# A change to a kernel

A Trainium2 kernel in Tile. Each change is traced through the code before it is run; then its result is given, and at the end why.

## The inputs

From the reference program:

~~~python
kernel_name = 'mk_seq_postln_d2_jaxref_r4_7ae0bc'
~~~

The reference program's inputs, by name, type and shape:

~~~text
L0_attn_x: float32 [2, 1024, 512]
L0_attn_cos: float32 [1024, 32]
L0_attn_sin: float32 [1024, 32]
L0_attn_Wq: float32 [512, 512]
L0_attn_Wk: float32 [512, 512]
L0_attn_Wv: float32 [512, 512]
L0_attn_Wo: float32 [512, 512]
L0_ffn_gate_up_packed: int32 [2816, 64]
L0_ffn_gate_up_scales: float16 [4, 2816]
L0_ffn_down_packed: int32 [512, 176]
L0_ffn_down_scales: float16 [11, 512]
L1_attn_Wq: float32 [32, 512]
L1_attn_Wk: float32 [32, 512]
L1_attn_Wog: float32 [512, 512]
L1_attn_Wig: float32 [512, 512]
L1_attn_Wo: float32 [512, 512]
L1_attn_g_norm_w: float32 [512]
L1_ffn_router_weight: float32 [512]
L1_ffn_router_bias: float32 [1]
L1_ffn_w1: float32 [512, 2048]
L1_ffn_b1: float32 [2048]
L1_ffn_w2: float32 [2048, 512]
L1_ffn_b2: float32 [512]
~~~

## The kernel

This version passes the check below.

~~~python
from contextlib import ExitStack
import numpy as np
import concourse.bass as bass
import concourse.tile as tile
from concourse import mybir
from concourse._compat import with_exitstack
F32 = mybir.dt.float32
F32R = mybir.dt.float32r
F16 = mybir.dt.float16
BF16 = mybir.dt.bfloat16
I32 = mybir.dt.int32
AF = mybir.ActivationFunctionType
ALU = mybir.AluOpType
AX = mybir.AxisListType
PSUM = bass.MemoryType.PSUM
DRAM = bass.MemoryType.DRAM
P = 128
B, T, C = 2, 1024, 512
NB = 4
KC = C // P
I_FF = 1408
NI = I_FF // P
DFF = 2048
NF = DFF // P
TOPK = 512
CH = 64
FG = 2 * NI
CODE = -(1 << 31) + 0x0E000000
UNIT = 2.0**14
def _constants():
    t = np.arange(P)
    tt, ii = t[:, None], t[None, :]
    same = (tt // CH) == (ii // CH)
    mid = (ii // CH) * CH + CH // 2 - 1
    e1 = np.where(same & (tt > mid) & (tt <= ii), 1.0, 0.0)
    e1 -= np.where(same & (tt > ii) & (tt <= mid), 1.0, 0.0)
    e2 = np.where(ii < CH, (tt > ii) & (tt < CH), (tt >= CH) & (tt <= ii)) * 1.0
    e3 = (tt <= ii) * 1.0
    parts = {
        "ident": np.eye(P),
        "cm": -np.concatenate([e1, -e1, e2, e3], axis=1),
        "suf": -1.0 * (tt > ii),
        "caus": same & (tt <= ii),
        "tril": ii < tt,
        "heads": np.concatenate([(tt // 32) == (ii // 32), (tt // 32) == np.arange(4)[None, :]], axis=1),
        "one": np.ones((P, 1)),
        "eps5": np.full((P, 1), 1e-5),
        "eps6": np.full((P, 1), 1e-6),
        "eps5q": np.full((P, 1), 1e-5 / 4),
    }
    at, n = {}, 0
    for name, a in parts.items():
        at[name] = (n, a.shape[1])
        n += a.shape[1]
    table = np.concatenate([np.asarray(a, np.float32) for a in parts.values()], axis=1)
    shift = (28 - 4 * (t % 8)).astype(np.int32)[:, None]
    return table, at, shift
_TABLE, _AT, _SHIFT = _constants()
@with_exitstack
def body(ctx: ExitStack, tc: tile.TileContext, a: dict, out: bass.AP):
    nc = tc.nc
    cpool = ctx.enter_context(tc.tile_pool(name="const", bufs=1))
    xpool = ctx.enter_context(tc.tile_pool(name="x", bufs=1))
    xtp = ctx.enter_context(tc.tile_pool(name="xT", bufs=3))
    wpool = ctx.enter_context(tc.tile_pool(name="w", bufs=1))
    sp = ctx.enter_context(tc.tile_pool(name="small", bufs=3))
    pmm = ctx.enter_context(tc.tile_pool(name="pmm", bufs=4, space=PSUM))
    pacc = ctx.enter_context(tc.tile_pool(name="pacc", bufs=4, space=PSUM))
    dram = ctx.enter_context(tc.tile_pool(name="dram", bufs=1, space=DRAM))
    def mm_bank(name):
        return pmm.tile([P, 512], F32, tag="mm", name=name)
    def acc_bank(name):
        return pacc.tile([P, 512], F32, tag="acc", name=name)
    table = cpool.tile([P, _TABLE.shape[1]], F32, name="table")
    nc.scalar.dma_start(out=table, in_=a["table"])
    def const(name):
        at, n = _AT[name]
        return table[:, at : at + n]
    ident = const("ident")
    wa0 = wpool.tile([P, 4, KC, C], F32, tag="A", name="wa0")
    Wq, Wk, Wv, Wo = (wa0[:, i] for i in range(4))
    x_t = [xpool.tile([P, 4, C], F32, tag=f"x{i}", name=f"x{i}") for i in range(NB)]
    def load_w(dst, name):
        nc.sync.dma_start(out=dst, in_=a[name].rearrange("(k p) o -> p k o", p=P))
    def load_xT(blk):
        t = xtp.tile([P, KC, 512], F32, tag="xT", name=f"x0T{blk}")
        nc.sync.dma_start(
            out=t, in_=a["xT"][:, blk * 512 : (blk + 1) * 512].rearrange("(k p) t -> p k t", p=P)
        )
        return t
    load_w(Wk, "WkT")
    xT = {0: load_xT(0)}
    load_w(Wv, "WvT")
    xT[1] = load_xT(1)
    load_w(Wq, "WqT")
    load_w(Wo, "WoT")
    for blk in range(NB):
        nc.scalar.dma_start(
            out=x_t[blk], in_=a["x"][blk * 512 : (blk + 1) * 512, :].rearrange("(c p) d -> p c d", p=P)
        )
    shift = cpool.tile([P, 1], I32, name="shift")
    nc.scalar.dma_start(out=shift, in_=a["shift"])
    gw = cpool.tile([P, KC], F32, name="gw")
    nc.scalar.dma_start(out=gw, in_=a["gw"])
    b1 = cpool.tile([P, NF], F32, name="b1")
    nc.scalar.dma_start(out=b1, in_=a["b1"])
    rw = cpool.tile([P, C], F32, name="rw")
    nc.scalar.dma_start(out=rw, in_=a["rw"].to_broadcast([P, C]))
    b2 = cpool.tile([P, C], F32, name="b2")
    nc.scalar.dma_start(out=b2, in_=a["b2"].to_broadcast([P, C]))
    rb = cpool.tile([P, 1], F32, name="rb")
    nc.scalar.dma_start(out=rb, in_=a["rb"].to_broadcast([P, 1]))
    wqk = cpool.tile([P, KC, 64], F32, name="wqk")
    nc.scalar.dma_start(out=wqk[:, :, 0:32], in_=a["W1qT"].rearrange("(k p) o -> p k o", p=P))
    nc.scalar.dma_start(out=wqk[:, :, 32:64], in_=a["W1kT"].rearrange("(k p) o -> p k o", p=P))
    def layernorm(x, mv, eps="eps5"):
        n = x.shape[1]
        rs = sp.tile([P, 4], F32, tag="rs", name="rs")
        nc.scalar.activation(rs[:, :n], mv[:, :, 1], AF.Sqrt, bias=const(eps))
        nc.vector.reciprocal(rs[:, :n], rs[:, :n])
        for i in range(n):
            nc.vector.tensor_scalar(x[:, i], x[:, i], mv[:, i, 0:1], rs[:, i : i + 1], ALU.subtract, ALU.mult)
    def row_stats(mv, x):
        st = sp.tile([P, 6], F32, tag="st", name="st")
        nc.vector.bn_stats(st, x)
        nc.vector.bn_aggr(mv, st)
    def transposed(x, name):
        pt = mm_bank(name)
        for k in range(KC):
            nc.tensor.transpose(pt[:, k * P : (k + 1) * P], x[:, k * P : (k + 1) * P], ident)
        return pt
    def transpose_block(blk, name):
        t = xtp.tile([P, KC, 512], F32, tag="xT", name=name)
        for i in range(4):
            pt = transposed(x_t[blk][:, i], f"{name}p")
            nc.scalar.copy(t[:, :, i * P : (i + 1) * P], pt.rearrange("p (k t) -> p k t", k=KC))
        return t
    def split_block(blk, name, pool):
        hi = xtp.tile([P, KC, 512], F32R, tag="xT", name=f"{name}h")
        lo = pool.tile([P, KC, 512], F32R, tag="lo", name=f"{name}l")
        for i in range(4):
            pt = transposed(x_t[blk][:, i], f"{name}p").rearrange("p (k t) -> p k t", k=KC)
            cut = slice(i * P, (i + 1) * P)
            nc.scalar.copy(hi[:, :, cut], pt)
            nc.vector.tensor_sub(lo[:, :, cut], pt, hi[:, :, cut].bitcast(F32))
        return hi, lo
    def project(ps, lhs, w, start=True, stop=True):
        for k in range(KC):
            nc.tensor.matmul(ps, lhs[:, k], w[:, k], start=start and k == 0, stop=stop and k == KC - 1)
    fp4 = ctx.enter_context(ExitStack())
    wfp4 = fp4.enter_context(tc.tile_pool(name="wfp4", bufs=1))
    wgu = wfp4.tile([P, KC, 2 * I_FF], F32R, name="wgu")
    wdn = wfp4.tile([P, NI, C], F32, name="wdn")
    gus = wfp4.tile([KC * FG, P], F16, name="gus")
    nc.scalar.dma_start(out=gus, in_=a["gus"].rearrange("k (f p) -> (k f) p", p=P))
    s1 = ctx.enter_context(ExitStack())
    wk = s1.enter_context(tc.tile_pool(name="s1", bufs=2))
    dq = s1.enter_context(tc.tile_pool(name="dq", bufs=2))
    def unpack(dst, packed, scales, n):
        pk = dq.tile([P, 704], I32, tag="pk", name="pk")[:, :n]
        src = bass.AP(packed.tensor, packed.offset, [packed.ap[0], (0, 8), packed.ap[1]])
        nc.sync.dma_start(out=pk, in_=src)
        nc.vector.tensor_scalar(pk, pk, shift, 3, ALU.logical_shift_left, ALU.arith_shift_right)
        nc.vector.tensor_scalar(pk, pk, CODE, None, ALU.bitwise_and)
        half = pk.bitcast(F16).rearrange("p (n two) -> p n two", two=2)[:, :, 1]
        if scales is None:
            nc.gpsimd.tensor_scalar(dst, half, UNIT, None, ALU.mult)
        else:
            sc = dq.tile([P, C], F16, tag="sc", name="sc")[:, :n]
            nc.sync.dma_start(out=sc, in_=scales.to_broadcast([P, n]))
            nc.vector.scalar_tensor_tensor(dst, half, UNIT, sc, ALU.mult, ALU.mult)
    def unpacking():
        n = 704
        for j in range(2 * I_FF // n):
            cut = slice(j * n, (j + 1) * n)
            for g in range(KC):
                yield wgu[:, g, cut], a["gu"][16 * g : 16 * (g + 1), cut], None, n
        for g in range(NI):
            yield wdn[:, g], a["dn"][16 * g : 16 * (g + 1), :], a["dns"][g : g + 1, :], C
    to_unpack = unpacking()
    def unpack_some(n):
        for _ in range(n):
            job = next(to_unpack, None)
            if job is not None:
                unpack(*job)
    def elu1(dst, ps):
        e = wk.tile([P, C], F32, tag="e", name="e")
        nc.vector.tensor_scalar_min(e, ps, 0.0)
        nc.scalar.activation(e, e, AF.Exp)
        nc.vector.scalar_tensor_tensor(dst, ps, 0.0, e, ALU.max, ALU.add)
    for b in range(B):
        kv = [acc_bank(f"kv{b}_{c}") for c in range(KC)]
        pending = None
        def add_kv(i, k, v):
            for c in range(KC):
                nc.tensor.matmul(
                    kv[c][:, : P + 1], k[:, c * P : (c + 1) * P], v[:, c], start=i == 0, stop=i == 7
                )
        for i in range(8):
            lhs = xT[2 * b + i // 4][:, :, (i % 4) * P : (i % 4 + 1) * P]
            kp, vp = mm_bank("kp"), mm_bank("vp")
            project(kp, lhs, Wk)
            project(vp, lhs, Wv)
            if pending is not None:
                add_kv(*pending)
            k = wk.tile([P, C], F32, tag="k", name="k")
            elu1(k, kp)
            v = wk.tile([P, KC, P + 1], F32, tag="v", name="v")
            nc.gpsimd.memset(v[:, :, P : P + 1], 1.0)
            nc.scalar.copy(v[:, :, :P], vp.rearrange("p (c e) -> p c e", c=KC))
            pending = (i, k, v)
            unpack_some(1)
        add_kv(*pending)
        kvm = wk.tile([P, KC, P + 4], F32, tag="kvm", name="kvm", bufs=1)
        heads = const("heads")
        for c in range(KC):
            nc.vector.tensor_mul(kvm[:, c, :P], kv[c][:, :P], heads[:, :P])
            nc.vector.tensor_scalar_mul(kvm[:, c, P:], heads[:, P:], kv[c][:, P : P + 1])
        for j in range(2):
            blk = 2 * b + j
            qT = []
            for c in range(KC):
                qp = mm_bank("qp")
                for k in range(KC):
                    nc.tensor.matmul(
                        qp, Wq[:, k, c * P : (c + 1) * P], xT[blk][:, k], start=k == 0, stop=k == KC - 1
                    )
                q = wk.tile([P, 512], F32, tag="q", name="q", bufs=4)
                elu1(q, qp)
                qT.append(q)
            if blk < 2:
                xT[blk + 2] = load_xT(blk + 2)
            mv = sp.tile([P, 4, 2], F32, tag="mv", name="mv")
            for i in range(4):
                oz = wk.tile([P, KC, 4, 32], F32, tag="oz", name="oz")
                for h in range(2):
                    num = mm_bank("num")[:, : 2 * (P + 4)].rearrange("p (c e) -> p c e", c=2)
                    for c in range(2):
                        nc.tensor.matmul(
                            num[:, c], qT[2 * h + c][:, i * P : (i + 1) * P], kvm[:, 2 * h + c], start=True, stop=True
                        )
                    z = sp.tile([P, 2, 4], F32, tag="z", name="z")
                    nc.vector.tensor_scalar_add(z, num[:, :, P:], 1e-6)
                    nc.vector.reciprocal(z, z)
                    nc.vector.tensor_mul(
                        oz[:, 2 * h : 2 * h + 2],
                        num[:, :, :P].rearrange("p c (h e) -> p c h e", h=4),
                        z.unsqueeze(3).to_broadcast([P, 2, 4, 32]),
                    )
                pt = transposed(oz.rearrange("p c h e -> p (c h e)"), "ozT")
                oT = wk.tile([P, KC, P], F32, tag="oT", name="oT")
                nc.scalar.copy(oT.rearrange("p k t -> p (k t)"), pt)
                ao = acc_bank("ao")
                project(ao, oT, Wo)
                x = x_t[blk][:, i]
                nc.vector.tensor_add(x, ao, x)
                row_stats(mv[:, i], x)
                unpack_some(1)
            layernorm(x_t[blk], mv)
    unpack_some(1000)
    s1.close()
    w1 = wpool.tile([P, KC, DFF], F32, tag="A", name="w1")
    nc.sync.dma_start(out=w1, in_=a["w1"].rearrange("(k p) f -> p k f", p=P))
    with tc.tile_pool(name="s2", bufs=2) as wk2:
        sg = wk2.tile([KC * FG, P], F32, name="sg", bufs=1)
        nc.vector.tensor_copy(sg, gus)
        pg = mm_bank("pg")
        nc.tensor.transpose(pg[:, : KC * FG], sg, ident[: KC * FG, : KC * FG])
        scale = wk2.tile([P, KC * FG], F32, name="scale", bufs=1)
        nc.scalar.copy(scale, pg[:, : KC * FG])
        def scaled_sum(f, parts, name):
            acc = wk2.tile([P, 512], F32, tag=name, name=name)
            for k in range(KC):
                ps = mm_bank(f"{name}p")
                for x in parts:
                    nc.tensor.matmul(
                        ps, wgu[:, k, f * P : (f + 1) * P], x[:, k], start=x is parts[0], stop=x is parts[1]
                    )
                s = scale[:, k * FG + f : k * FG + f + 1]
                if k == 0:
                    nc.scalar.activation(acc, ps, AF.Copy, scale=s)
                else:
                    nc.vector.scalar_tensor_tensor(acc, ps, s, acc, ALU.mult, ALU.add)
            return acc
        for blk in range(NB):
            parts = split_block(blk, "x1T", wk2)
            yp = [acc_bank(f"yp{i}") for i in range(4)]
            pending = None
            def add_y(f, h, part):
                for i in part:
                    nc.tensor.matmul(yp[i], h[:, i * P : (i + 1) * P], wdn[:, f], start=f == 0, stop=f == NI - 1)
            for f in range(NI):
                gate = scaled_sum(f, parts, "gate")
                if pending is not None:
                    add_y(*pending, (0, 1))
                up = scaled_sum(NI + f, parts, "up")
                if pending is not None:
                    add_y(*pending, (2, 3))
                g = wk2.tile([P, 512], F32, tag="g", name="g")
                nc.scalar.activation(g, gate, AF.Silu)
                h = wk2.tile([P, 512], F32, tag="h2", name="h", bufs=3)
                nc.vector.tensor_mul(h, up, g)
                pending = (f, h)
            add_y(*pending, range(4))
            ms = sp.tile([P, 4], F32, tag="ms", name="ms")
            for i in range(4):
                sq = wk2.tile([P, C], F32, tag="sq", name="sq")
                nc.scalar.activation(sq, yp[i], AF.Square, accum_out=ms[:, i : i + 1])
            nc.scalar.activation(ms, ms, AF.Sqrt, bias=const("eps6"), scale=1.0 / C)
            nc.vector.reciprocal(ms, ms)
            mv = sp.tile([P, 4, 2], F32, tag="mv", name="mv")
            for i in range(4):
                x = x_t[blk][:, i]
                nc.vector.scalar_tensor_tensor(x, yp[i], ms[:, i : i + 1], x, ALU.mult, ALU.add)
                row_stats(mv[:, i], x)
            layernorm(x_t[blk], mv)
    fp4.close()
    w34 = ctx.enter_context(tc.tile_pool(name="w34", bufs=1))
    wa1 = w34.tile([P, 3, KC, C], F32, name="wa1")
    for i, name in enumerate(("WogT", "WigT", "W1oT")):
        load_w(wa1[:, i], name)
    Wog, Wig, W1o = (wa1[:, i] for i in range(3))
    w2 = w34.tile([P, NF, C], F32, name="w2")
    nc.sync.dma_start(out=w2, in_=a["w2"].rearrange("(f p) d -> p f d", p=P))
    picked = [dram.tile([TOPK, C], F32, name=f"picked{b}") for b in range(B)]
    processed = [dram.tile([TOPK, C], F32, name=f"processed{b}") for b in range(B)]
    score = [cpool.tile([P, 8], F32, name=f"score{b}") for b in range(B)]
    index = [cpool.tile([P, 8], I32, name=f"index{b}") for b in range(B)]
    weight = [cpool.tile([P, 8], F32, name=f"weight{b}") for b in range(B)]
    def gla(b, wk):
        xT = [transpose_block(2 * b + g, "x2T") for g in range(2)]
        lp = mm_bank("lp")
        for i in range(8):
            for k in range(KC):
                nc.tensor.matmul(
                    lp[:, i * 64 : (i + 1) * 64],
                    xT[i // 4][:, k, (i % 4) * P : (i % 4 + 1) * P],
                    wqk[:, k],
                    start=k == 0,
                    stop=k == KC - 1,
                )
        lg = lp.rearrange("p (i d) -> p i d", d=64)
        q = wk.tile([P, 8, 32], F32, tag="q3", name="q3", bufs=1)
        k = wk.tile([P, 8, 32], F32, tag="k3", name="k3", bufs=1)
        l = wk.tile([P, 8, 32], F32, tag="l3", name="l3", bufs=1)
        red = sp.tile([P, 8], F32, tag="red", name="red")
        nc.vector.tensor_reduce(red, lg[:, :, :32], AX.X, ALU.max)
        nc.vector.tensor_sub(q, lg[:, :, :32], red.unsqueeze(2).to_broadcast([P, 8, 32]))
        nc.scalar.activation(k, lg[:, :, 32:], AF.Sigmoid)
        nc.scalar.activation(q, q, AF.Exp)
        nc.scalar.activation(l, k, AF.Exp)
        nc.scalar.activation(l, l, AF.Ln, bias=const("one"))
        den = sp.tile([P, 8], F32, tag="den", name="den")
        nc.vector.tensor_reduce(den, q, AX.X, ALU.add)
        nc.vector.reciprocal(den, den)
        nc.vector.tensor_mul(q, q, den.unsqueeze(2).to_broadcast([P, 8, 32]))
        ep = mm_bank("ep")
        nc.tensor.matmul(ep[:, :256], const("suf"), l.rearrange("p i d -> p (i d)"), start=True, stop=True)
        ks = wk.tile([P, 8, 32], F32, tag="ks", name="ks", bufs=1)
        nc.scalar.activation(ks.rearrange("p i d -> p (i d)"), ep[:, :256], AF.Exp)
        nc.vector.tensor_mul(ks, ks, k)
        kd = wk.tile([P, 8, 4, 32], F32, tag="kd", name="kd", bufs=1)
        nc.gpsimd.tensor_copy(kd, ks.unsqueeze(2).to_broadcast([P, 8, 4, 32]))
        l4 = wk.tile([P, 8, 4, 32], F32, tag="l4", name="l4", bufs=1)
        nc.gpsimd.tensor_copy(l4, l.unsqueeze(2).to_broadcast([P, 8, 4, 32]))
        dp = mm_bank("dp")
        for i in range(8):
            nc.tensor.matmul(
                dp[:, i : i + 1], l4[:, i].rearrange("p r d -> p (r d)"), const("one"), start=True, stop=True
            )
        decay = sp.tile([P, 8], F32, tag="decay", name="decay")
        nc.scalar.activation(decay, dp[:, :8], AF.Exp, scale=-1.0)
        S = None
        for g in range(2):
            blk = 2 * b + g
            part = slice(4 * g, 4 * g + 4)
            def flat(x):
                return x[:, part].rearrange("p i d -> p (i d)")
            cp = mm_bank("cp")
            nc.tensor.matmul(cp, flat(l), const("cm"), start=True, stop=True)
            ex = wk.tile([P, 512], F32, tag="ex", name="ex")
            nc.scalar.activation(ex, cp, AF.Exp)
            tp = mm_bank("tp")
            nc.tensor.transpose(tp[:, :P], flat(q), ident)
            nc.tensor.transpose(tp[:, P : 2 * P], flat(k), ident)
            qp, kp = tp[:, :P], tp[:, P : 2 * P]
            qm = wk.tile([P, P], F32, tag="qm", name="qm")
            km = wk.tile([P, P], F32, tag="km", name="km")
            qk = wk.tile([P, P], F32, tag="qk", name="qk")
            qi = wk.tile([P, P], F32, tag="qi", name="qi")
            nc.vector.tensor_mul(qm, qp, ex[:, :P])
            nc.vector.tensor_mul(km, kp, ex[:, P : 2 * P])
            nc.vector.tensor_mul(qk[:, :CH], kp[:, :CH], ex[:, 256 : 256 + CH])
            nc.vector.tensor_mul(qk[:, CH:], qp[:, CH:], ex[:, 256 + CH : 384])
            nc.vector.tensor_mul(qi, qp, ex[:, 384:])
            o = wk.tile([P, 4, C], F32, tag="o", name="o", bufs=1)
            ms = sp.tile([P, 4], F32, tag="ms", name="ms3")
            for i in range(4):
                t = 4 * g + i
                v = x_t[blk][:, i]
                rows = slice(32 * i, 32 * i + 32)
                sc = mm_bank("sc")
                nc.tensor.matmul(sc[:, :P], km[rows], qm[rows], start=True, stop=True)
                nc.tensor.matmul(sc[:CH, P : P + CH], qk[rows, :CH], qk[rows, CH:], start=True, stop=True)
                A = wk.tile([P, P], F32, tag="A3", name="A3")
                nc.vector.tensor_mul(A, sc[:, :P], const("caus"))
                nc.vector.tensor_copy(A[:CH, CH:], sc[:CH, P : P + CH])
                op = acc_bank("op")
                if S is not None:
                    nc.tensor.matmul(op, qi[rows], S[rows], start=True, stop=False)
                nc.tensor.matmul(op, A, v, start=S is None, stop=True)
                if t < 7:
                    up = mm_bank("up3")
                    nc.tensor.matmul(up, kd[:, t].rearrange("p r d -> p (r d)"), v, start=True, stop=True)
                    Sn = wk.tile([P, C], F32, tag="S", name="S")
                    if S is None:
                        nc.vector.tensor_copy(Sn, up)
                    else:
                        nc.vector.scalar_tensor_tensor(Sn, S, decay[:, t : t + 1], up, ALU.mult, ALU.add)
                    S = Sn
                nc.scalar.copy(o[:, i], op)
                sq = wk.tile([P, C], F32, tag="sq3", name="sq3")
                nc.scalar.activation(sq, op, AF.Square, accum_out=ms[:, i : i + 1])
            nc.scalar.activation(ms, ms, AF.Sqrt, bias=const("eps5"), scale=1.0 / C)
            nc.vector.reciprocal(ms, ms)
            mv = sp.tile([P, 4, 2], F32, tag="mv", name="mv")
            for i in range(4):
                pt = transposed(o[:, i], "oT3")
                oT = wk.tile([P, KC, P], F32, tag="oT3", name="oT3")
                nc.scalar.copy(oT.rearrange("p k t -> p (k t)"), pt)
                go = acc_bank("go")
                project(go, xT[g][:, :, i * P : (i + 1) * P], Wig, stop=False)
                project(go, oT, Wog, start=False)
                u = wk.tile([P, C], F32, tag="u", name="u")
                nc.scalar.activation(u, go, AF.Silu)
                nc.vector.scalar_tensor_tensor(u, o[:, i], ms[:, i : i + 1], u, ALU.mult, ALU.mult)
                pt = transposed(u, "uT")
                uT = wk.tile([P, KC, P], F32, tag="uT", name="uT")
                nc.vector.tensor_mul(
                    uT, pt.rearrange("p (k t) -> p k t", k=KC), gw.unsqueeze(2).to_broadcast([P, KC, P])
                )
                ao = acc_bank("ao3")
                project(ao, uT, W1o)
                x = x_t[blk][:, i]
                nc.vector.tensor_add(x, ao, x)
                row_stats(mv[:, i], x)
            layernorm(x_t[blk], mv)
            for i in range(4):
                sq = wk.tile([P, C], F32, tag="sq3", name="sq3")
                nc.vector.scalar_tensor_tensor(
                    sq, x_t[blk][:, i], 1.0, rw, ALU.mult, ALU.mult,
                    accum_out=score[b][:, 4 * g + i : 4 * g + i + 1],
                )
        nc.vector.tensor_scalar_add(score[b], score[b], rb)
    def route(b, wk):
        s = score[b]
        row = wk.tile([P, T], F32, tag="row", name="row", bufs=1)
        for h in range(2):
            rp = mm_bank("rp")
            for i in range(4):
                col = s[:, 4 * h + i : 4 * h + i + 1]
                nc.tensor.transpose(rp[:, i * P : (i + 1) * P], col.to_broadcast([P, P]), ident)
            nc.scalar.copy(row[:, h * 512 : (h + 1) * 512], rp)
        cnt = wk.tile([P, 8, 3], F32, tag="cnt", name="cnt", bufs=1)
        nc.gpsimd.memset(cnt, 0.0)
        for i in range(8):
            col = s[:, i : i + 1]
            cmp = wk.tile([P, T], BF16, tag="sq3", name="cmp")
            if i:
                nc.vector.tensor_scalar(
                    cmp[:, : i * P], row[:, : i * P], col, None, ALU.is_ge, ALU.add, accum_out=cnt[:, i, 0:1]
                )
            nc.vector.tensor_scalar(
                cmp[:, i * P :], row[:, i * P :], col, None, ALU.is_gt, ALU.add, accum_out=cnt[:, i, 1:2]
            )
            nc.vector.scalar_tensor_tensor(
                cmp[:, :P], row[:, i * P : (i + 1) * P], col, const("tril"), ALU.is_equal, ALU.mult,
                accum_out=cnt[:, i, 2:3],
            )
        rank = sp.tile([P, 8], F32, tag="rank", name="rank")
        nc.vector.tensor_reduce(rank, cnt, AX.X, ALU.add)
        nc.vector.tensor_copy(index[b], rank)
        nc.scalar.activation(weight[b], s, AF.Sigmoid)
        nc.vector.tensor_scalar_mul(weight[b], weight[b], 0.5)
        nc.vector.scalar_tensor_tensor(weight[b], rank, float(TOPK), weight[b], ALU.is_lt, ALU.mult)
        for i in range(8):
            nc.gpsimd.indirect_dma_start(
                out=picked[b][:, :],
                out_offset=bass.IndirectOffsetOnAxis(ap=index[b][:, i : i + 1], axis=0),
                in_=x_t[2 * b + i // 4][:, i % 4],
                in_offset=None,
                bounds_check=TOPK - 1,
                oob_is_err=False,
            )
    def ffn(b, wk):
        xs = wk.tile([P, 4, C], F32, tag="o", name="xs", bufs=1)
        nc.sync.dma_start(out=xs, in_=picked[b].rearrange("(c p) d -> p c d", p=P))
        xsT = xtp.tile([P, KC, 512], F32, tag="xT", name="xsT")
        for i in range(4):
            pt = transposed(xs[:, i], "xsTp")
            nc.scalar.copy(xsT[:, :, i * P : (i + 1) * P], pt.rearrange("p (k t) -> p k t", k=KC))
        yp = [acc_bank(f"zp{i}") for i in range(4)]
        pending = None
        def add_y(f, h):
            for i in range(4):
                nc.tensor.matmul(yp[i], h[:, i * P : (i + 1) * P], w2[:, f], start=f == 0, stop=f == NF - 1)
        for f in range(NF):
            hp = mm_bank("hp")
            for k in range(KC):
                nc.tensor.matmul(hp, w1[:, k, f * P : (f + 1) * P], xsT[:, k], start=k == 0, stop=k == KC - 1)
            if pending is not None:
                add_y(*pending)
            h = wk.tile([P, 512], F32, tag="u", name="h4")
            nc.scalar.activation(h, hp, AF.Gelu_apprx_tanh, bias=b1[:, f : f + 1])
            pending = (f, h)
        add_y(*pending)
        for i in range(4):
            y = wk.tile([P, C], F32, tag="uT", name="y")
            nc.vector.tensor_add(y, yp[i], b2)
            nc.sync.dma_start(out=processed[b][i * P : (i + 1) * P, :], in_=y)
    def combine(b, wk):
        for g in range(2):
            blk = 2 * b + g
            mv = sp.tile([P, 4, 2], F32, tag="mv", name="mv")
            for i in range(4):
                t = 4 * g + i
                y = wk.tile([P, C], F32, tag="oT3", name="back")
                nc.gpsimd.memset(y, 0.0)
                nc.gpsimd.indirect_dma_start(
                    out=y[:, :],
                    out_offset=None,
                    in_=processed[b][:, :],
                    in_offset=bass.IndirectOffsetOnAxis(ap=index[b][:, t : t + 1], axis=0),
                    bounds_check=TOPK - 1,
                    oob_is_err=False,
                )
                x = x_t[blk][:, i]
                nc.vector.scalar_tensor_tensor(x, y, weight[b][:, t : t + 1], x, ALU.mult, ALU.add)
                row_stats(mv[:, i], x)
            layernorm(x_t[blk], mv, "eps5q")
            nc.sync.dma_start(
                out=out[blk * 512 : (blk + 1) * 512, :].rearrange("(c p) d -> p c d", p=P), in_=x_t[blk]
            )
    with tc.tile_pool(name="s34", bufs=2) as wk:
        for b in range(B):
            gla(b, wk)
            route(b, wk)
        for b in range(B):
            ffn(b, wk)
            combine(b, wk)
def kernel(**inputs):
    import concourse.bacc as bacc
    from concourse.bass_utils import run_bass_kernel_spmd
    def get(name):
        return np.asarray(inputs[name])
    def turned(name):
        return np.ascontiguousarray(get(name).T)
    x = get("L0_attn_x").reshape(B * T, C)
    arrays = {
        "x": np.ascontiguousarray(x),
        "xT": np.ascontiguousarray(x.T),
        "WqT": turned("L0_attn_Wq"),
        "WkT": turned("L0_attn_Wk"),
        "WvT": turned("L0_attn_Wv"),
        "WoT": turned("L0_attn_Wo"),
        "gu": turned("L0_ffn_gate_up_packed"),
        "gus": np.ascontiguousarray(get("L0_ffn_gate_up_scales")),
        "dn": turned("L0_ffn_down_packed"),
        "dns": np.ascontiguousarray(get("L0_ffn_down_scales")),
        "W1qT": turned("L1_attn_Wq"),
        "W1kT": turned("L1_attn_Wk"),
        "WogT": turned("L1_attn_Wog"),
        "WigT": turned("L1_attn_Wig"),
        "W1oT": turned("L1_attn_Wo"),
        "gw": np.ascontiguousarray(get("L1_attn_g_norm_w").reshape(KC, P).T),
        "rw": get("L1_ffn_router_weight").reshape(1, C),
        "rb": get("L1_ffn_router_bias").reshape(1, 1),
        "w1": np.ascontiguousarray(get("L1_ffn_w1")),
        "b1": np.ascontiguousarray(get("L1_ffn_b1").reshape(NF, P).T),
        "w2": np.ascontiguousarray(get("L1_ffn_w2")),
        "b2": get("L1_ffn_b2").reshape(1, C),
        "table": _TABLE,
        "shift": _SHIFT,
    }
    nc = bacc.Bacc("TRN2", target_bir_lowering=False, num_devices=1)
    aps = {
        name: nc.dram_tensor(f"in_{name}", v.shape, mybir.dt.from_np(v.dtype), kind="ExternalInput").ap()
        for name, v in arrays.items()
    }
    out = nc.dram_tensor("out", (B * T, C), F32, kind="ExternalOutput").ap()
    with tile.TileContext(nc) as tc:
        body(tc, aps, out)
    r = run_bass_kernel_spmd(nc, [{f"in_{name}": v for name, v in arrays.items()}], core_ids=[0])
    return r.results[0]["out"].reshape(B, T, C)
~~~

## The check

Each version is built for the chip and then run in the instruction-level simulator with its race detector on. The run must end, and the outputs must be finite and agree with the reference within bounds. A version can fail by a data race, a semaphore race, a deadlock, NaN or inf, wrong values, a read of memory that it has not written, or a refusal by the build. The simulator fills memory that was never written with NaN and refuses most reads of bytes that still belong to an earlier tile. Tile gives a tile its slot at its first write; tiles of one tag take their slots in the order in which the code first writes them, while other ready work may be reordered; a deadlock over slots is found when the kernel is built.

## Change 1, to the kernel above

~~~diff
--- before.py
+++ after.py
@@ -23,6 +23,7 @@
 DFF = 2048
 NF = DFF // P
 TOPK = 512
+ROW = C + 4
 CH = 64
 FG = 2 * NI
 CODE = -(1 << 31) + 0x0E000000
@@ -44,6 +45,7 @@
         "tril": ii < tt,
         "heads": np.concatenate([(tt // 32) == (ii // 32), (tt // 32) == np.arange(4)[None, :]], axis=1),
         "one": np.ones((P, 1)),
+        "place": tt + P * np.arange(4 * NB)[None, :],
         "eps5": np.full((P, 1), 1e-5),
         "eps6": np.full((P, 1), 1e-6),
         "eps5q": np.full((P, 1), 1e-5 / 4),
@@ -79,7 +81,12 @@
     ident = const("ident")
     wa0 = wpool.tile([P, 4, KC, C], F32, tag="A", name="wa0")
     Wq, Wk, Wv, Wo = (wa0[:, i] for i in range(4))
-    x_t = [xpool.tile([P, 4, C], F32, tag=f"x{i}", name=f"x{i}") for i in range(NB)]
+    x_row = [xpool.tile([P, 4, ROW], F32, tag=f"x{i}", name=f"x{i}") for i in range(NB)]
+    x_t = [x[:, :, :C] for x in x_row]
+    for blk in range(NB):
+        nc.gpsimd.tensor_copy(
+            x_row[blk][:, :, C:], const("place")[:, 4 * blk : 4 * blk + 4].unsqueeze(2).to_broadcast([P, 4, ROW - C])
+        )
     def load_w(dst, name):
         nc.sync.dma_start(out=dst, in_=a[name].rearrange("(k p) o -> p k o", p=P))
     def load_xT(blk):
@@ -322,11 +329,9 @@
     Wog, Wig, W1o = (wa1[:, i] for i in range(3))
     w2 = w34.tile([P, NF, C], F32, name="w2")
     nc.sync.dma_start(out=w2, in_=a["w2"].rearrange("(f p) d -> p f d", p=P))
-    picked = [dram.tile([TOPK, C], F32, name=f"picked{b}") for b in range(B)]
-    processed = [dram.tile([TOPK, C], F32, name=f"processed{b}") for b in range(B)]
+    picked = [dram.tile([TOPK, ROW], F32, name=f"picked{b}") for b in range(B)]
     score = [cpool.tile([P, 8], F32, name=f"score{b}") for b in range(B)]
     index = [cpool.tile([P, 8], I32, name=f"index{b}") for b in range(B)]
-    weight = [cpool.tile([P, 8], F32, name=f"weight{b}") for b in range(B)]
     def gla(b, wk):
         xT = [transpose_block(2 * b + g, "x2T") for g in range(2)]
         lp = mm_bank("lp")
@@ -378,7 +383,7 @@
                 return x[:, part].rearrange("p i d -> p (i d)")
             cp = mm_bank("cp")
             nc.tensor.matmul(cp, flat(l), const("cm"), start=True, stop=True)
-            ex = wk.tile([P, 512], F32, tag="ex", name="ex")
+            ex = wk.tile([P, 512], F32, tag="ex", name="ex", bufs=1)
             nc.scalar.activation(ex, cp, AF.Exp)
             tp = mm_bank("tp")
             nc.tensor.transpose(tp[:, :P], flat(q), ident)
@@ -480,66 +485,79 @@
         rank = sp.tile([P, 8], F32, tag="rank", name="rank")
         nc.vector.tensor_reduce(rank, cnt, AX.X, ALU.add)
         nc.vector.tensor_copy(index[b], rank)
-        nc.scalar.activation(weight[b], s, AF.Sigmoid)
-        nc.vector.tensor_scalar_mul(weight[b], weight[b], 0.5)
-        nc.vector.scalar_tensor_tensor(weight[b], rank, float(TOPK), weight[b], ALU.is_lt, ALU.mult)
         for i in range(8):
             nc.gpsimd.indirect_dma_start(
                 out=picked[b][:, :],
                 out_offset=bass.IndirectOffsetOnAxis(ap=index[b][:, i : i + 1], axis=0),
-                in_=x_t[2 * b + i // 4][:, i % 4],
+                in_=x_row[2 * b + i // 4][:, i % 4],
                 in_offset=None,
                 bounds_check=TOPK - 1,
                 oob_is_err=False,
             )
+    def unpicked(b, wk):
+        for g in range(2):
+            blk = 2 * b + g
+            mv = sp.tile([P, 4, 2], F32, tag="mv", name="mv")
+            for i in range(4):
+                row_stats(mv[:, i], x_t[blk][:, i])
+            layernorm(x_t[blk], mv, "eps5q")
+            nc.sync.dma_start(
+                out=out[blk * 512 : (blk + 1) * 512, :].rearrange("(c p) d -> p c d", p=P), in_=x_t[blk]
+            )
     def ffn(b, wk):
-        xs = wk.tile([P, 4, C], F32, tag="o", name="xs", bufs=1)
+        xs = wk.tile([P, 4, ROW], F32, tag="o", name="xs", bufs=1)
         nc.sync.dma_start(out=xs, in_=picked[b].rearrange("(c p) d -> p c d", p=P))
         xsT = xtp.tile([P, KC, 512], F32, tag="xT", name="xsT")
         for i in range(4):
             pt = transposed(xs[:, i], "xsTp")
             nc.scalar.copy(xsT[:, :, i * P : (i + 1) * P], pt.rearrange("p (k t) -> p k t", k=KC))
         yp = [acc_bank(f"zp{i}") for i in range(4)]
-        pending = None
-        def add_y(f, h):
-            for i in range(4):
-                nc.tensor.matmul(yp[i], h[:, i * P : (i + 1) * P], w2[:, f], start=f == 0, stop=f == NF - 1)
+        place = sp.tile([P, 4], I32, tag="place", name="place")
+        weight = sp.tile([P, 4], F32, tag="weight", name="weight")
+        pending = []
+        def add_y(i, f, h):
+            nc.tensor.matmul(yp[i], h[:, i * P : (i + 1) * P], w2[:, f], start=f == 0, stop=f == NF - 1)
         for f in range(NF):
             hp = mm_bank("hp")
             for k in range(KC):
                 nc.tensor.matmul(hp, w1[:, k, f * P : (f + 1) * P], xsT[:, k], start=k == 0, stop=k == KC - 1)
-            if pending is not None:
-                add_y(*pending)
-            h = wk.tile([P, 512], F32, tag="u", name="h4")
+            if len(pending) == 2:
+                for i in range(4):
+                    add_y(i, *pending[0])
+                pending.pop(0)
+            h = wk.tile([P, 512], F32, tag=("u", "uT")[f % 2], name="h4")
             nc.scalar.activation(h, hp, AF.Gelu_apprx_tanh, bias=b1[:, f : f + 1])
-            pending = (f, h)
-        add_y(*pending)
+            pending.append((f, h))
+            if f == 4:
+                nc.vector.tensor_copy(place, xs[:, :, C])
+                for i in range(4):
+                    sq = wk.tile([P, C], F32, tag="sq3", name="sq3")
+                    nc.vector.scalar_tensor_tensor(
+                        sq, xs[:, i, :C], 1.0, rw, ALU.mult, ALU.mult, accum_out=weight[:, i : i + 1]
+                    )
+                nc.vector.tensor_scalar(weight, weight, rb, 0.5, ALU.add, ALU.mult)
+                nc.scalar.activation(weight, weight, AF.Tanh)
+                nc.vector.tensor_scalar(weight, weight, 0.25, 0.25, ALU.mult, ALU.add)
+                for i in range(4):
+                    x = xs[:, i, :C]
+                    nc.vector.scalar_tensor_tensor(x, b2, weight[:, i : i + 1], x, ALU.mult, ALU.add)
+            if f == 8:
+                unpicked(b, wk)
         for i in range(4):
-            y = wk.tile([P, C], F32, tag="uT", name="y")
-            nc.vector.tensor_add(y, yp[i], b2)
-            nc.sync.dma_start(out=processed[b][i * P : (i + 1) * P, :], in_=y)
-    def combine(b, wk):
-        for g in range(2):
-            blk = 2 * b + g
-            mv = sp.tile([P, 4, 2], F32, tag="mv", name="mv")
-            for i in range(4):
-                t = 4 * g + i
-                y = wk.tile([P, C], F32, tag="oT3", name="back")
-                nc.gpsimd.memset(y, 0.0)
-                nc.gpsimd.indirect_dma_start(
-                    out=y[:, :],
-                    out_offset=None,
-                    in_=processed[b][:, :],
-                    in_offset=bass.IndirectOffsetOnAxis(ap=index[b][:, t : t + 1], axis=0),
-                    bounds_check=TOPK - 1,
-                    oob_is_err=False,
-                )
-                x = x_t[blk][:, i]
-                nc.vector.scalar_tensor_tensor(x, y, weight[b][:, t : t + 1], x, ALU.mult, ALU.add)
-                row_stats(mv[:, i], x)
-            layernorm(x_t[blk], mv, "eps5q")
-            nc.sync.dma_start(
-                out=out[blk * 512 : (blk + 1) * 512, :].rearrange("(c p) d -> p c d", p=P), in_=x_t[blk]
+            for f, h in pending:
+                add_y(i, f, h)
+            x = xs[:, i, :C]
+            nc.vector.scalar_tensor_tensor(x, yp[i], weight[:, i : i + 1], x, ALU.mult, ALU.add)
+            mv = sp.tile([P, 1, 2], F32, tag="mv4", name="mv4")
+            row_stats(mv[:, 0], x)
+            layernorm(xs[:, i : i + 1, :C], mv, "eps5q")
+            nc.gpsimd.indirect_dma_start(
+                out=out[:, :],
+                out_offset=bass.IndirectOffsetOnAxis(ap=place[:, i : i + 1], axis=0),
+                in_=xs[:, i, :C],
+                in_offset=None,
+                bounds_check=B * T - 1,
+                oob_is_err=False,
             )
     with tc.tile_pool(name="s34", bufs=2) as wk:
         for b in range(B):
@@ -547,7 +565,6 @@
             route(b, wk)
         for b in range(B):
             ffn(b, wk)
-            combine(b, wk)
 def kernel(**inputs):
     import concourse.bacc as bacc
     from concourse.bass_utils import run_bass_kernel_spmd
~~~

### Trace

1. The hunks in order.
- `ROW = C + 4` = 516.
- The table gains `place`, 16 columns holding `p + 128*j`.
- Tags `x0..x3` become `x_row` [128,4,516]; `x_t` is the `:C` view; GpSimd fills columns 512:516.
- `picked` widens to [512,516]; `processed` and the per-batch `weight` go.
- Tag `ex` drops to `bufs=1`.
- `route` loses the weight lines and scatters `x_row`. New `unpicked` normalises `x_t` in place and stores all of it to `out`.
- `ffn`: `xs` is 516 wide (tag `o`); new `place`, `weight`, `mv4` in `sp`; `pending` two deep; `h` alternates tags `u`, `uT`; a final indirect scatter into `out`.
- `combine` and its call go, with the gather from `processed`.

2. Is the place column right? Token c·128+p of block blk is `out` row blk·512 + c·128 + p, by `"(c p) d -> p c d"`. The copy takes table column j = 4·blk + c, value p + 128·(4·blk + c), the same number. For blk=3, c=3, p=127 it is 2047 = `B * T - 1`, exact in fp32. Both operands are SBUF, legal for GpSimd. The only later writers of these tiles use `x_t`, columns below 512, so the value survives to `route`. The `x` load writes the disjoint columns 0:512.

3. Space. The x tiles grow 4 × 4 × 16 B = 256 B, the table 64 B. The new `sp` tags are padded to 32 B, three slots each: 288 B. About 0.6 KiB is added to every stage.
Persistent pools: x 33,024; xT 3 × 8,192 = 24,576; w 32,768; const about 9,700 (table 1,176 columns = 4,704, `rw` and `b2` 4,096, `wqk` 1,024 brings it to about 10,200); small about 1,300. Sum about 102,000.
Stage 1: wfp4 45,056 + 22,528 + 256 = 67,840; s1 e 4,096, k 4,096, v 4,160, kvm 2,112, q 8,192, oz 4,096, oT 4,096 = 30,848; dq 5,632 + 2,048 = 7,680. Total about 208,400 against about 212,992 usable. In bytes: const 4,704 + 2,048 + 2,048 + 1,024 + 64 (`b1`) + 96 + 128 (`score`, `index`) = 10,112; small 13 tags × 96 = 1,248; persistent 101,728; total 208,096, margin near 4,900. It fits.
Last stage: w34 57,344; s34: q3, k3, l3, ks 4,096; kd, l4 8,192; ex 2,048; qm..qi 4,096; o 8,256; A3 1,024; S, oT3, u, uT 16,384; sq3 4,096; row 4,096; cnt 96 = 52,384. Total 211,456, margin 1,536 B. The passing version had ex at 4,096 and lacked about 600 B of growth, so it was roughly 1,400 B larger. The new total is under one that built.

4. `ex` with one slot: g=1 writes it after the five `tensor_mul` readers of g=0, which depend only on `tp` and `ex` of g=0. No cycle.

5. Is `picked` fully written before `ffn` reads it? Ranks count is_ge on earlier chunks, is_gt on the rest, plus ties in-chunk through `tril`: a permutation of 0..1023. Ranks 0..511 each land once with 516 columns; higher ranks exceed `bounds_check=TOPK - 1` and are dropped. So all of `xs` is defined. `transposed(xs[:, i])` reads k·128 slices up to 512 only.

6. The `pending` loop. f=0: h0 in `u`, pending [0]. f=1: h1 in `uT`. f=2: length 2, add_y(0) with `start=True`, pop, h2 in `u` second slot. f=4: add_y(2); h4 takes h0's slot, whose readers ran at f=2. f=15: add_y(13), pending becomes [14, 15]. The tail runs 14 then 15 per i, `stop` at f=15. Each `yp[i]` has its own bank and gets 16 terms. At most two h are live, one per tag, each with two slots. `pacc` has four slots for four `yp`; `unpicked` uses no PSUM. For b=1 the `yp` slots free after the b=0 tail reads, which wait on nothing from b=1. `xs` of b=1 (tag `o`, one slot) waits for the b=0 scatters, which are issued earlier.

7. Values. Old: LN(x + (yp + b2)·0.5·sigmoid(s)) for picked rows, LN(x) otherwise. New: weight = tanh(0.5·(dot + rb))·0.25 + 0.25; sigmoid(s) = 0.5 + 0.5·tanh(s/2), so this is 0.5·sigmoid(s). The dot is recomputed from `xs[:, i, :C]` before the in-place `x += b2·w`, with the same instruction form as the score. `tensor_scalar(weight, weight, rb, 0.5, ...)` mixes one pointer scalar and an immediate; the Trainium skill, page "VectorE: DVE Perf Modes", restricts dtype only for two pointer scalars. The in-place write to `xs` at f=4 follows the transposes through Tile's WAR tracking on the tile. `place` is an fp32 to int32 copy of exact integers. The tail adds yp·w, then `layernorm` with n=1: `rs[:, :1]` from `mv[:, :, 1]`, shape [128,1]. The `yp[i]` operand is the single PSUM input. Values match.

8. Does `unpicked` disturb the scatter source? It rewrites `x_t` in place at f=8. The `route` scatters read `x_row`, the same pool tile, so Tile's access history orders the write after the reads. `unpicked(0)` touches blocks 0 and 1 only.

9. The writes to `out`. Previously each row was written once, by disjoint DMAs. Now `unpicked` stores all 1,024 rows of batch b from the SP queue, and four GpSimd scatters name `out[:, :]`, overwriting 512 of them. The result needs the scatter last. Is there a data chain? The scatter depends on `xs` and `place`, not on completion of the store; the Trainium skill, page "DMA: Bandwidth & Descriptors", says a semaphore wait on the earlier DMA is the only ordering between DMAs. So the order rests on a WAW edge from Tile. `out` is an external tensor and not a pool tile; whether Tile's per-instruction hook records accesses to it is not in the printed lines. Tile generates semaphore waits from RAW, WAR and WAW tracking, and these instructions are traced under the same `TileContext` with overlapping patterns on one tensor handle, in the right program order: store at f=8, scatters after f=15. The four scatters also overlap by pattern, with disjoint rows in fact; `unpicked(1)` overlaps the b=0 scatters by pattern only, as their indices stay below 1,024. The same edge would order those. No printed line removes or bypasses tracking.

10. Weighing. Space, slots, coverage of `picked` and arithmetic close on printed lines. The one open point is the scatter into `out` after the `unpicked` store; it closes if Tile draws the WAW edge, with `if f == 8: unpicked(b, wk)` placing the store first. If not, a data race on DRAM would be the first fault. The forecast is a pass, with that race as the main risk.

Verdict before the run: it passes the check (chance of passing: 70 in 100).

### Result

The version passed the check. It also gave the right result on a Trainium2 chip.

## Why change 1 passed

A near version read memory that it had not written, or went out of bounds:

~~~text
RuntimeError: Attempt to read data for sbuf tensor x0_81 (id: 8) accessed memory that's partially uninitialized
~~~

From that version to this one:

~~~diff
--- before.py
+++ after.py
@@ -24,5 +24,5 @@
 NF = DFF // P
 TOPK = 512
-ROW = C + 8
+ROW = C + 4
 CH = 64
 FG = 2 * NI
@@ -86,5 +86,5 @@
     for blk in range(NB):
         nc.gpsimd.tensor_copy(
-            x_row[blk][:, :, C : C + 1], const("place")[:, 4 * blk : 4 * blk + 4].unsqueeze(2)
+            x_row[blk][:, :, C:], const("place")[:, 4 * blk : 4 * blk + 4].unsqueeze(2).to_broadcast([P, 4, ROW - C])
         )
     def load_w(dst, name):
~~~

The change widens the x tiles to `ROW` columns, and `route` now scatters whole rows: `in_=x_row[2 * b + i // 4][:, i % 4]`. That DMA reads all 516 columns. The `x` load and the later writes through `x_t` cover only 0:512. The last four columns are written by one instruction, the GpSimd copy into `x_row[blk][:, :, C:]` with `.to_broadcast([P, 4, ROW - C])`.

The deciding rule comes from the check and its message: every SBUF byte that a DMA reads must have been written, even if the value is never used.

The near version wrote only `C : C + 1`, so the columns after `C` stayed unwritten. The message names `x0_81`, "partially uninitialized", but no instruction. The reader is likely the first scatter of `route(0, wk)`, the first read past column `C`. The kernel before the change had no padding and scattered `x_t`, which was fully loaded.

`ffn` computes only with `xs[:, :, C]` and the columns below `C`, so the unwritten padding would likely not change a chip result (not run).

The other tight place is `out`, where the scatters must land after the store in `unpicked`. `if f == 8` traces the store first. The ordering edge is not printed. The race detector reported nothing, and the chip run gave the right result.

The trace in hindsight. The forecast was right. Steps 2, 5 and 9 carried it. Step 1 noted the fill of 512:516, but no step tested that the scatter's source is written in all 516 columns, which is where the near version broke.

Step 3 is false at "small 13 tags × 96 = 1,248": `sp` has 12 tags, 1,152 B. Persistent space is 101,632, not 101,728; stage 1 totals 208,000, not 208,096; the last stage 211,360 with a margin of about 1,500, not 211,456 and 1,536.

Step 9 rested on unprinted tracking of `out`. The pass settles that doubt for the simulator, and the chip run agrees without showing the edge. The build settles the space.

To carry over. When a tile gains padding columns and a DMA moves the full row, list the writer of every column that DMA reads, including columns that nothing later uses.
